# A change to a kernel

A Trainium2 kernel in raw Bass. Each change is traced through the code before it is run; then its result is given, and at the end why.

## The inputs

From the reference program:

~~~python
kernel_name = 'mk_perceiver_d1_seqx_r4_40e0aa'
~~~

The reference program's inputs, by name, type and shape:

~~~text
x: float32 [64, 32, 512]
ctx_512: float32 [64, 257, 128]
L0_xattn_Wq: float32 [2048, 512]
L0_xattn_w_kc_q: float32 [16, 128, 384]
L0_xattn_w_kc_kv: float32 [16, 128, 128]
L0_xattn_W_qr: float32 [16, 384, 64]
L0_xattn_W_kr: float32 [16, 128, 64]
L0_xattn_Wo: float32 [512, 2048]
L0_attn_basis_q: float32 [64, 512]
L0_attn_phase_q: float32 [512, 64]
L0_attn_amp_q: float32 [512, 64]
L0_attn_basis_k: float32 [64, 512]
L0_attn_phase_k: float32 [512, 64]
L0_attn_amp_k: float32 [512, 64]
L0_attn_basis_v: float32 [64, 512]
L0_attn_phase_v: float32 [512, 64]
L0_attn_amp_v: float32 [512, 64]
L0_attn_basis_o: float32 [64, 512]
L0_attn_phase_o: float32 [512, 64]
L0_attn_amp_o: float32 [512, 64]
L0_ffn_amp_w: float32 [512, 512]
L0_ffn_amp_b: float32 [512]
L0_ffn_ph_w: float32 [512, 512]
L0_ffn_ph_b: float32 [512]
L0_ffn_ent_w: float32 [2, 512, 2048]
L0_ffn_ent_b: float32 [2, 2048]
L0_ffn_ent_pw: float32 [2, 2048, 512]
L0_ffn_ent_pb: float32 [2, 512]
L0_ffn_path_w: float32 [2, 2, 512, 512]
L0_ffn_path_b: float32 [2, 2, 512]
L0_ffn_phase: float32 [2, 2, 512]
L0_ffn_ln3_g: float32 [2, 512]
L0_ffn_ln3_b: float32 [2, 512]
L0_ffn_ln4_g: float32 [2, 512]
L0_ffn_ln4_b: float32 [2, 512]
~~~

## The kernel

This version passes the check below. Parts that the changes do not touch are left out, as marked.

~~~python
from contextlib import ExitStack
import numpy as np
import concourse.bass as bass
from concourse import mybir
ALU = mybir.AluOpType
ACT = mybir.ActivationFunctionType
F32 = mybir.dt.float32
F32R = mybir.dt.float32r
AX_X = mybir.AxisListType.X
P = 128
B, S, D = 64, 32, 512
L, DC = 257, 128
H, K = 16, 128
# ... lines 14 to 16 left out
TILES = B * S // P
BT = P // S
CD, CQ, CF = D // P, DQ // P, FE // P
SG = 8
NSG = S // SG
HG = 4
EPS = 1e-5
PI = float(np.pi)
W_Q, W_KCQ, W_QR, W_QR2, W_KR, W_KV, W_O, W_ALL = np.cumsum([0, D, DQ, CQ * R, CQ * R, P, P, D]).tolist()
def wait(engine, sem, value):
    if isinstance(value, int) and value <= 0:
        return
    engine.wait_ge(sem, value)
def repeat(engine, count, body):
    body(0)
    with engine.Fori(1, count) as i:
        body(i)
def repeat_to_last(engine, count, body):
    body(0)
    with engine.Fori(1, count - 1) as i:
        body(i)
    body(count - 1, final=True)
def multiply_parts(nc, out, left, right, start, stop):
    nc.tensor.matmul(out, left[0], right[0], start=start, stop=False)
    nc.tensor.matmul(out, left[0], right[1], start=False, stop=False)
# ... lines 42 to 58 stand in the diff
        used = []
        def sem(name):
# ... lines 61 to 74 stand in the diff
            return part[:, :, :, bass.ds(t * BT, BT)].rearrange("p c s b -> p c b s")
# ... lines 76 to 107 stand in the diff
                for u in range(4):
                    pe.wait_ge(normed, 4 * i + u + 1)
                    wait(pe, stored, 4 * i + u - 1)
                    for c in range(CD):
                        last = nc.tensor.transpose(flipped[:, u % 2, c * P:(c + 1) * P], xn[:, u, c * P:(c + 1) * P], ident[:])
                    last.then_inc(turned, 1)
# ... lines 114 to 131 stand in the diff
        sb = lambda n, s: ctx.enter_context(nc.sbuf_tensor(n, s, F32))
        used = []
        def sem(name):
            handle = ctx.enter_context(nc.semaphore(name))
            used.append(handle.num)
            return handle
        pair = lambda n, s: [ctx.enter_context(nc.sbuf_tensor(f"{n}_{part}", s, F32R)) for part in ("high", "low")]
        w = sb("b_w", [P, HG, W_ALL])
        w_parts = pair("b_w_parts", [P, 2, W_QR])
        table = sb("b_table", [P, 2, CQ, S])
        rot = sb("b_rot", [P, 2, CQ, SG, R])
        rot_parts = pair("b_rot_parts", [P, 2, CQ, SG, R])
        sin_part = sb("b_sin_part", [P, 2, CQ, SG, R])
        q_sb = sb("b_q", [P, 2, SG * B])
        m_sb = sb("b_m", [P, 2, SG * R])
        qr_sb = sb("b_qr", [R, 2, SG * B])
        w_vo = sb("b_w_vo", [P, 2, D])
        staged = sb("b_staged", [P, 2, B, HG // 2, S])
        ps = ctx.enter_context(nc.psum_tensor("b_ps", [P, 8, D], F32))
        w_loaded = [sem(f"b_w_loaded{u}") for u in range(HG)]
        staged_out = [sem(f"b_staged_out{u}") for u in range(2)]
        w_vo_out = [sem(f"b_w_vo_out{u}") for u in range(2)]
# ... lines 154 to 157 left out
        a_done, a_stored = sem("b_a_done"), sem("b_a_stored")
# ... lines 159 to 161 left out
        STEPS = HG * NSG
        TURNS = H // HG
        LAST = TURNS * STEPS
# ... lines 165 to 167 left out
        def a_count(i, hh, g):
            return (NSG + 1) * (HG * i + hh) + g + 1
        @block.sync
        def _(sp):
            def load(i, hh):
                wait(sp, qc_done, NSG * (HG * (i - 1) + hh + 1))
                sp.dma_start(w[:, hh], packed[bass.ds(HG * i + hh, 1)].rearrange("h p n -> p (h n)")).then_inc(w_loaded[hh], 16)
            def store(i, pair):
                sp.wait_ge(qc_stored, STEPS * i + (pair + 1) * STEPS // 2)
                sp.dma_start(q_out[:, :, bass.ds((2 * i + pair) * HG // 2 * S, HG // 2 * S)],
                             staged[:, pair].rearrange("p b h s -> p b (h s)")).then_inc(staged_out[pair], 16)
            def store_weights(i, hh):
                sp.wait_ge(a_stored, a_count(i, hh, NSG))
                sp.dma_start(w_vo_dram[:, bass.ds(HG * i + hh, 1)].rearrange("p h n -> p (h n)"), w_vo[:, hh % 2]).then_inc(w_vo_out[hh % 2], 16)
            sp.dma_start(table[:], rope_q).then_inc(table_loaded, 16)
            for hh in range(HG):
                load(0, hh)
            with sp.Fori(0, TURNS - 1) as i:
                for pair in range(2):
                    for hh in (2 * pair, 2 * pair + 1):
                        store_weights(i, hh)
                        load(i + 1, hh)
                    store(i, pair)
            for pair in range(2):
                for hh in (2 * pair, 2 * pair + 1):
                    store_weights(TURNS - 1, hh)
                store(TURNS - 1, pair)
            for pair in range(2):
                sp.wait_ge(staged_out[pair], 16 * TURNS)
                sp.wait_ge(w_vo_out[pair], 16 * 2 * TURNS)
        def rotated(engine, out, hh, g, column, which):
# ... lines 199 to 201 left out
            return engine.tensor_tensor(out, weight.to_broadcast(shape), angle.to_broadcast(shape), ALU.mult)
# ... lines 203 to 205 left out
            def body(i):
                for hh, g, m in turn_steps:
                    n = STEPS * i + m
                    if g == 0:
                        pool.wait_ge(w_loaded[hh], 16 * (i + 1))
                    wait(pool, rot_summed, n - 1)
                    rotated(nc.gpsimd, sin_part[:, m % 2], hh, g, W_QR2, 1).then_inc(sin_ready, 1)
            repeat(pool, TURNS, body)
        @block.vector
        def _(dve):
            def store_m(n, slot):
                dve.wait_ge(m_done, n + 1)
                wait(dve, qr_done, n - 1)
                nc.vector.tensor_copy(m_sb[:, slot], ps[:, 2 + slot]).then_inc(m_stored, 1)
# ... lines 220 to 228 left out
            def add_sin_part(n, m):
                dve.wait_ge(sin_ready, n + 1)
                dve.wait_ge(cos_ready, n + 1)
                nc.vector.tensor_tensor(rot[:, m % 2], rot[:, m % 2], sin_part[:, m % 2], ALU.add).then_inc(rot_summed, 1)
# ... lines 233 to 236 left out
            def body(i, final=False):
                first = isinstance(i, int) and i == 0
                for hh, g, m in turn_steps:
                    n = STEPS * i + m
                    more = not (final and m == STEPS - 1)
                    if more:
                        cos_part(i + (m + 1) // STEPS, n + 1, (m + 1) % STEPS)
                    if m or not first:
                        store_m(n - 1, (m - 1) % 2)
                    dve.wait_ge(rot_rounded, n + 1)
                    low_part(nc, rot_parts[1][:, m % 2], rot[:, m % 2], rot_parts[0][:, m % 2]).then_inc(rot_ready, 1)
                    if more:
                        add_sin_part(n + 1, (m + 1) % 2)
                    if g == 2 and not (final and hh == HG - 1):
                        split_weights(HG * i + hh + 1, (hh + 1) % HG)
# ... lines 252 to 254 left out
        def _(pe):
            def project_query(i, hh, g):
                if g == 0:
                    pe.wait_ge(w_split, HG * i + hh + 1)
                wait(pe, a_stored, a_count(i, hh, g) - 2)
# ... lines 260 to 271 left out
            def output_weight(i, hh):
                pe.wait_ge(a_stored, a_count(i, hh, NSG) - 2)
                nc.tensor.matmul(ps[:, (hh + NSG) % 2], w[:, hh, W_KV:W_KV + P], w[:, hh, W_O:W_O + D],
                                 start=True, stop=True).then_inc(a_done, 1)
            def reduce_query(n, m, i):
                hh, g = (m % STEPS) // NSG, m % NSG
                pe.wait_ge(m_stored, n + 1)
                pe.wait_ge(a_stored, a_count(i if m >= 0 else i - 1, hh, g))
# ... lines 280 to 290 left out
            def body(i):
                first = isinstance(i, int)
                for hh, g, m in turn_steps:
                    n = STEPS * i + m
                    project_query(i, hh, g)
                    product_m(n, m, hh)
                    if g == NSG - 1:
                        output_weight(i, hh)
                    if m >= 2 or not first:
                        carry_query(n - 2, m - 2)
                    if m >= 1 or not first:
                        reduce_query(n - 1, m - 1, i)
# ... lines 303 to 307 left out
        def _(act):
            def store_qr(n, m):
                act.wait_ge(qr_done, n + 1)
                wait(act, qc_done, n - 1)
                nc.scalar.activation(qr_sb[:, m % 2], ps[0:R, 4 + m % 2], ACT.Copy).then_inc(qr_stored, 1)
            def store_qc(n, m):
# ... lines 314 to 316 left out
                nc.scalar.activation(out, ps[:, 6 + m % 2].rearrange("p (s b) -> p s b", s=SG), ACT.Copy).then_inc(qc_stored, 1)
            def round_weights(i, head, hh):
                act.wait_ge(w_loaded[hh], 16 * (i + 1))
                wait(act, m_done, NSG * (head - 1))
                nc.scalar.activation(w_parts[0][:, hh % 2], w[:, hh, 0:W_QR], ACT.Copy).then_inc(w_rounded, 1)
            def round_rotated(n, m):
                act.wait_ge(rot_summed, n + 1)
                wait(act, m_done, n - 1)
                nc.scalar.activation(rot_parts[0][:, m % 2], rot[:, m % 2], ACT.Copy).then_inc(rot_rounded, 1)
            round_weights(0, 0, 0)
            round_rotated(0, 0)
            def body(i, final=False):
                first = isinstance(i, int) and i == 0
                for hh, g, m in turn_steps:
# ... lines 331 to 333 left out
                    nc.scalar.activation(q_sb[:, m % 2], ps[:, (hh + g) % 2], ACT.Copy).then_inc(a_stored, 1)
                    if g == NSG - 1:
# ... lines 336 to 338 left out
                        nc.scalar.activation(w_vo[:, hh % 2], ps[:, (hh + NSG) % 2], ACT.Copy).then_inc(a_stored, 1)
# ... lines 340 to 354 left out
def cross_attention(nc, cache_t, rope_kv, x, q_dram, w_vo_dram, x1, stat, ident, left_counted):
    with ExitStack() as ctx:
        sb = lambda n, s, dtype=F32: ctx.enter_context(nc.sbuf_tensor(n, s, dtype))
        pair = lambda n, s: [sb(f"{n}_{part}", s, F32R) for part in ("high", "low")]
        sem = lambda n: ctx.enter_context(nc.semaphore(n))
        CH = H // HG
        STEPS = BT * CH
# ... lines 362 to 370 left out
        total = sb("c_total", [P, 4])
# ... lines 372 to 378 left out
        scratch = sb("c_scratch", [P, D])
        row_sum, neg_mean, squares = (sb(f"c_{n}", [P, 1]) for n in ("row_sum", "neg_mean", "squares"))
# ... lines 381 to 385 left out
        table_loaded, x_loaded = sem("c_table_loaded"), sem("c_x_loaded")
# ... lines 387 to 389 left out
        scored, peaked, exped, normed = sem("c_scored"), sem("c_peaked"), sem("c_exped"), sem("c_normed")
        turned, et_stored, mix_done, mix_stored = sem("c_turned"), sem("c_et_stored"), sem("c_mix_done"), sem("c_mix_stored")
# ... lines 392 to 394 left out
        centred, squared, kept = sem("c_centred"), sem("c_squared"), sem("c_kept")
# ... lines 396 to 398 left out
        x_tiles = x.rearrange("(t p) d -> t p d", p=P)
# ... lines 400 to 402 left out
            def body(i):
                for u in range(BT):
                    b = BT * i + u
                    wait(sp, rotated_, b - BT + 1)
                    at = bass.ds(b, 1)
                    sp.dma_start(raw[:, u], cache_t[at].rearrange("b d l -> d (b l)")).then_inc(raw_loaded[u], 16)
                    half = DC // 2
                    for lo, hi in ((0, half), (half, 0)):
                        sp.dma_start(swapped[lo:lo + half, u], cache_t[at, hi:hi + half].rearrange("b d l -> d (b l)")).then_inc(raw_loaded[u], 16)
                    wait(sp, scored, CH * (b - BT + 1))
                    sp.dma_start(q[:, u], q_in[at].rearrange("b d x -> d (b x)")).then_inc(q_loaded[u], 16)
                sp.dma_start(x1[:, bass.ds(i, 1)].rearrange("p t d -> p (t d)"),
                             x_tiles[bass.ds(i, 1)].rearrange("t p d -> p (t d)")).then_inc(x_loaded, 16)
# ... lines 416 to 421 left out
            def body(i):
                for u in range(BT):
                    b = BT * i + u
                    pool.wait_ge(raw_loaded[u], 48 * (i + 1))
                    nc.gpsimd.tensor_tensor(part[:, 0], raw[:, u], table[:, 0], ALU.mult).then_inc(pool_chained, 1)
                    nc.gpsimd.tensor_tensor(part[:, 1], swapped[:, u], table[:, 1], ALU.mult).then_inc(pool_chained, 1)
                    pool.wait_ge(pool_chained, 2 * b + 2)
                    wait(pool, scored, CH * (b - BT + 1))
                    wait(pool, kv_turned, b - BT + 1)
                    nc.gpsimd.tensor_tensor(kv_t[:, u], part[:, 0], part[:, 1], ALU.add).then_inc(rotated_, 1)
                    pool.wait_ge(rotated_, b + 1)
            repeat(pool, TILES, body)
        @block.vector
        def _(dve):
# ... lines 436 to 440 left out
            def normalise(n, j):
                k = j % 4
                dve.wait_ge(exped, n + 1)
                nc.vector.reciprocal(inverse[:, k:k + 1], total[:, k:k + 1]).then_inc(dve_chained, 1)
                dve.wait_ge(dve_chained, n + 1)
                nc.vector.tensor_scalar(e[:, k], e[:, k], inverse[:, k:k + 1], None, ALU.mult).then_inc(normed, 1)
# ... lines 447 to 460 left out
            def body(i):
                first = isinstance(i, int)
                for j in range(STEPS):
                    n = STEPS * i + j
                    find_peak(n, j)
                    if j or not first:
                        normalise(n - 1, j - 1)
                    if j in stores:
                        back, u = stores[j]
                        if not (first and back):
                            store_mixed(i - back, u)
                    if j == 13 and not first:
                        add_out(i - 1)
                    if j == 15 and not first:
                        keep_moments(i - 1)
                    if first and j % CH == 3:
                        k = j // CH
                        dve.wait_ge(w_vo_rounded, k + 1)
                        low_part(nc, w_vo[1][:, 4 * k:4 * k + 4], w_vo_raw[:], w_vo[0][:, 4 * k:4 * k + 4]).then_inc(w_vo_split, 1)
# ... lines 480 to 489 left out
        def _(act):
            def exponential(n, j):
# ... lines 492 to 494 left out
                nc.scalar.activation(e[:, k], sc_ps[:, j % 2, 0:L], ACT.Exp, bias=peak[:, k:k + 1],
                                     accum_out=total[:, k:k + 1]).then_inc(exped, 1)
# ... lines 497 to 551 left out
        def _(pe):
            def score(n, b, t, j):
                u, c = j // CH, j % CH
                if c == 0:
                    pe.wait_ge(q_loaded[u], 16 * (t + 1))
                    pe.wait_ge(rotated_, b + 1)
                wait(pe, exped, n - 1)
                nc.tensor.matmul(sc_ps[:, j % 2, 0:L], q[:, u, c * P:(c + 1) * P], kv_t[:, u],
                                 start=True, stop=True).then_inc(scored, 1)
# ... lines 561 to 591 left out
            def body(i, first=False, final=False):
                for j in range(STEPS):
                    n, u = STEPS * i + j, j // CH
                    if not (final and j >= STEPS - 2):
                        ahead = (j + 2) % STEPS
                        t = i + (j + 2) // STEPS
                        score(n + 2, BT * t + ahead // CH, t, ahead)
                    if j % CH == 0:
                        turn_kv(BT * i + u, u)
                    if j in shares and not first:
                        project(i - 1, shares[j])
                    if j % CH == 2 and (j > CH or not first):
                        mix(BT * i + u - 1, (u - 1) % BT)
                    if j or not first:
                        turn_weights(n - 1, (j - 1) % STEPS)
# ... lines 607 to 615 left out
def root_deviations(nc, stat, eps, name):
    with nc.semaphore(f"{name}_rooted") as rooted, nc.semaphore(f"{name}_inverted") as inverted, nc.Block() as block:
        @block.scalar
        def _(act):
            nc.scalar.activation(stat[:, 1], stat[:, 1], ACT.Sqrt, bias=eps[:], scale=1.0 / D).then_inc(rooted, 1)
        @block.vector
        def _(dve):
            dve.wait_ge(rooted, 1)
            nc.vector.reciprocal(stat[:, 1], stat[:, 1]).then_inc(inverted, 1)
            dve.wait_ge(inverted, 1)
# ... lines 626 to 631 left out
def holo_weights(nc, amp_nat, phase_nat, basis_t, basis_o, amp_o, phase_o, half_pi, basis, score_w, value_w, out_w):
    with ExitStack() as ctx:
        sb = lambda n, s: ctx.enter_context(nc.sbuf_tensor(n, s, F32))
        sem = lambda n: ctx.enter_context(nc.semaphore(n))
# ... lines 636 to 640 left out
        ps = ctx.enter_context(nc.psum_tensor("h_ps", [P, 8, 512], F32))
# ... lines 642 to 656 left out
        def _(dve):
# ... lines 658 to 667 left out
            for n, step in enumerate(steps):
                step().then_inc(stepped, 1)
                dve.wait_ge(stepped, n + 1)
            dve.wait_ge(cosined, 2)
            nc.vector.tensor_tensor(amp[:], amp[:], phase[:], ALU.mult).then_inc(weighed, 1)
# ... lines 673 to 675 left out
            nc.vector.tensor_scalar(score_w[:].rearrange("p (t r) j -> p r t j", r=4),
                                    ps[0:HARM, 0:4, 0:4 * HARM].rearrange("p r (t j) -> p r t j", t=4),
                                    float(np.float32(1.0) / np.sqrt(np.float32(HD))), None, ALU.mult).then_inc(kept, 1)
            dve.wait_ge(kept, 1)
        @block.scalar
        def _(act):
# ... lines 682 to 684 left out
            nc.scalar.activation(phase[:], phase[:], ACT.Sin, bias=half_pi[:], scale=-1.0).then_inc(cosined, 1)
# ... lines 686 to 708 left out
def self_attention(nc, x1, stat, basis, score_w, value_w, out_w, ident, loads):
    with ExitStack() as ctx:
        sb = lambda n, s: ctx.enter_context(nc.sbuf_tensor(n, s, F32))
        sem = lambda n: ctx.enter_context(nc.semaphore(n))
        HH = 16
        xn = sb("d_xn", [P, 2, D])
# ... lines 715 to 717 left out
        u_sb = sb("d_u", [P, 2, BT, HG, S])
        shifted = sb("d_shifted", [P, 2, HH, S])
        e = sb("d_e", [P, 2, HH, S])
        peak, total, inverse = (sb(f"d_{n}", [P, 2, HH]) for n in ("peak", "total", "inverse"))
# ... lines 722 to 724 left out
        scratch = sb("d_scratch", [P, D])
        row_sum, neg_mean, squares = (sb(f"d_{n}", [P, 1]) for n in ("row_sum", "neg_mean", "squares"))
        ps = ctx.enter_context(nc.psum_tensor("d_ps", [P, 8, D], F32))
        T_BANK, R_BANK, U_BANK, S_BANK, P_BANK, Z_BANK = 0, 1, 2, 4, 5, 6
        fetched, normed, turned, turned_out = sem("d_fetched"), sem("d_normed"), sem("d_turned"), sem("d_turned_out")
        reduced_done, reduced_out = sem("d_reduced_done"), sem("d_reduced_out")
        u_done, u_out_a, u_out_d = sem("d_u_done"), sem("d_u_out_a"), sem("d_u_out_d")
        scored, peaked, shifted_out, exped, summed, inverted, weighed = (
            sem(f"d_{n}") for n in ("scored", "peaked", "shifted_out", "exped", "summed", "inverted", "weighed"))
        e_turned, e_out_a, e_out_d = sem("d_e_turned"), sem("d_e_out_a"), sem("d_e_out_d")
        z_done, z_out_a, z_out_d = sem("d_z_done"), sem("d_z_out_a"), sem("d_z_out_d")
        ro_done, ro_out, out_done, added = sem("d_ro_done"), sem("d_ro_out"), sem("d_out_done"), sem("d_added")
        centred, squared, kept, cleared = sem("d_centred"), sem("d_squared"), sem("d_kept"), sem("d_cleared")
        TURNS = TILES // 2
# ... lines 739 to 741 left out
        def copy_blocks(engine, batches):
            for b in batches:
                at = slice(b * S, (b + 1) * S)
                out, in_ = e_t[at, :, at], ps[at, P_BANK].rearrange("p (h s) -> p h s", h=HH)
                last = nc.vector.tensor_copy(out, in_) if engine == "dve" else nc.scalar.activation(out, in_, ACT.Copy)
            return last
# ... lines 748 to 751 left out
        def _(pool):
            nc.gpsimd.memset(e_t[:], 0.0).then_inc(cleared, 1)
            nc.gpsimd.memset(keys[:], 0.0).then_inc(cleared, 1)
            def body(i):
                for v in range(2):
                    t = 2 * i + v
                    wait(pool, turned, t - 1)
                    nc.gpsimd.tensor_tensor(xn[:, v], row_of(t), stat[:, 0, bass.ds(t, 1)].to_broadcast([P, D]), ALU.add).then_inc(fetched, 1)
                    pool.wait_ge(fetched, t + 1)
                    nc.gpsimd.tensor_tensor(xn[:, v], xn[:, v], stat[:, 1, bass.ds(t, 1)].to_broadcast([P, D]), ALU.mult).then_inc(normed, 1)
            repeat(pool, TURNS, body)
        @block.tensor
        def _(pe):
            def turn_input(t, v):
                pe.wait_ge(normed, t + 1)
                wait(pe, turned_out, t)
                for c in range(CD):
                    last = nc.tensor.transpose(ps[:, T_BANK, c * P:(c + 1) * P], xn[:, v, c * P:(c + 1) * P], ident[:])
                last.then_inc(turned, 1)
            def reduce_input(t, v):
# ... lines 772 to 774 left out
                for m in range(2):
                    for c in range(CD):
                        last = nc.tensor.matmul(ps[:, R_BANK, m * P:(m + 1) * P], basis[:, c, m * P:(m + 1) * P], xn_t[:, c],
                                                start=c == 0, stop=c == CD - 1)
                last.then_inc(reduced_done, 1)
            def score_weights(t, v):
                pe.wait_ge(reduced_out, t + 1)
                wait(pe, u_out_a, t)
                wait(pe, u_out_d, t)
                for g in range(2):
                    for k in range(HG):
                        h = 8 * g + 2 * k
                        last = nc.tensor.matmul(ps[:, U_BANK + g, k * P:(k + 1) * P], score_w[:, h:h + 2].rearrange("p h j -> p (h j)"),
                                                reduced[0:HARM, v], start=True, stop=True)
                last.then_inc(u_done, 1)
            def score(t, v):
                pe.wait_ge(u_out_a, t + 1)
                pe.wait_ge(u_out_d, t + 1)
                wait(pe, shifted_out, t)
                out = ps[:, S_BANK].rearrange("p (g q b s) -> p g b q s", g=2, q=2, b=BT)
                for g in range(2):
                    for b in range(BT):
                        last = nc.tensor.matmul(out[:, g, b], u_sb[:, g, b].rearrange("p k s -> p (k s)"),
                                                keys[:, v, b].rearrange("p q s -> p (q s)"), start=True, stop=True)
                last.then_inc(scored, 1)
            def value_weights(t, v):
                wait(pe, z_out_a, t)
                wait(pe, z_out_d, t)
                for g in range(2):
                    last = nc.tensor.matmul(ps[:, Z_BANK + g], reduced[HARM:2 * HARM, v],
                                            value_w[HARM:2 * HARM, 8 * g:8 * g + 8].rearrange("p h j -> p (h j)"), start=True, stop=True)
                last.then_inc(z_done, 1)
            def turn_weights(t, v):
                pe.wait_ge(weighed, t + 1)
                wait(pe, added, t)
                for c in range(HG):
                    last = nc.tensor.transpose(ps[:, P_BANK, c * P:(c + 1) * P],
                                               e[:, v, 4 * c:4 * c + 4].rearrange("p b s -> p (b s)"), ident[:])
                last.then_inc(e_turned, 1)
            def mix(t):
                for done in (e_out_a, e_out_d, z_out_a, z_out_d):
                    pe.wait_ge(done, t + 1)
                for h in range(HH):
                    last = nc.tensor.matmul(ps[0:HARM, R_BANK, 2 * P:3 * P], z_sb[:, h], e_t[:, h], start=h == 0, stop=h == HH - 1)
                last.then_inc(ro_done, 1)
            def project(t):
                pe.wait_ge(ro_out, t + 1)
                nc.tensor.matmul(ps[:, P_BANK], ro_sb[:], out_w[:], start=True, stop=True).then_inc(out_done, 1)
            def step(t, v, first=False, last=False):
                if not last:
                    turn_input(t, v)
                if not first:
# ... lines 827 to 841 stand in the diff
            with pe.Fori(1, TURNS) as i:
                step(2 * i, 0)
                step(2 * i + 1, 1)
            step(TILES, 0, last=True)
        @block.vector
        def _(dve):
            def shift(t, v):
                scores = ps[:, S_BANK].rearrange("p (h s) -> p h s", h=HH)
                dve.wait_ge(scored, t + 1)
                nc.vector.tensor_reduce(peak[:, v], scores, AX_X, ALU.max).then_inc(peaked, 1)
                dve.wait_ge(peaked, t + 1)
                nc.vector.tensor_tensor(shifted[:, v], scores, peak[:, v].unsqueeze(2).to_broadcast([P, HH, S]),
                                        ALU.subtract).then_inc(shifted_out, 1)
            def weigh(t, v):
                dve.wait_ge(exped, t + 1)
                nc.vector.tensor_reduce(total[:, v], e[:, v], AX_X, ALU.add).then_inc(summed, 1)
                dve.wait_ge(summed, t + 1)
                nc.vector.reciprocal(inverse[:, v], total[:, v]).then_inc(inverted, 1)
                dve.wait_ge(inverted, t + 1)
# ... lines 861 to 877 stand in the diff
                                                   accum_out=row_sum[:]).then_inc(added, 1)
                    dve.wait_ge(added, t)
                    nc.vector.tensor_scalar(neg_mean[:], row_sum[:], -1.0 / D, None, ALU.mult).then_inc(centred, 1)
                    dve.wait_ge(squared, t)
                    nc.vector.tensor_copy(stat[:, 0, bass.ds(t - 1, 1)], neg_mean[:])
                    nc.vector.tensor_copy(stat[:, 1, bass.ds(t - 1, 1)], squares[:]).then_inc(kept, 1)
            dve.wait_ge(cleared, 1)
            step(0, 0, first=True)
            step(1, 1)
            with dve.Fori(1, TURNS) as i:
                step(2 * i, 0)
                step(2 * i + 1, 1)
            step(TILES, 0, last=True)
        @block.scalar
        def _(act):
            def step(t, v, first=False, last=False):
                if not last:
                    act.wait_ge(turned, t + 1)
# ... lines 896 to 903 stand in the diff
                if not last:
                    act.wait_ge(reduced_done, t + 1)
                    wait(act, scored, t - 1)
                    wait(act, z_done, t - 1)
                    nc.scalar.activation(reduced[:, v], ps[:, R_BANK, 0:P], ACT.Copy)
                    for parity in range(2):
# ... lines 910 to 922 stand in the diff
                    nc.scalar.activation(ro_sb[:], ps[0:HARM, R_BANK, 2 * P:3 * P], ACT.Copy).then_inc(ro_out, 1)
                    act.wait_ge(centred, t)
                    wait(act, kept, t - 1)
                    nc.scalar.activation(scratch[:], row_of(t - 1), ACT.Square, bias=neg_mean[:], accum_out=squares[:]).then_inc(squared, 1)
            act.wait_ge(cleared, 2)
            step(0, 0, first=True)
            step(1, 1)
            with act.Fori(1, TURNS) as i:
                step(2 * i, 0)
                step(2 * i + 1, 1)
            step(TILES, 0, last=True)
LAYERS, PW, QUARTERS = 2, 2, 4
KQ = CF // QUARTERS
class FoldLoads:
    def __init__(self, nc, ctx, ent_in, ent_out, path, columns):
        sb = lambda n, s: ctx.enter_context(nc.sbuf_tensor(n, s, F32))
        sem = lambda n: ctx.enter_context(nc.semaphore(n))
        self.ent_in, self.ent_out, self.path, self.columns = ent_in, ent_out, path, columns
        self.left = sb("f_left", [P, CF // 2, D])
        self.right = sb("f_right", [P, CF // 2, D])
        self.paths = sb("f_paths", [P, PW, CD, D])
        self.col = sb("f_col", [P, 8 * CD + LAYERS * CF])
        self.quarter_loaded = [sem(f"f_quarter_loaded{q}") for q in range(2)]
        self.paths_loaded, self.col_loaded = sem("f_paths_loaded"), sem("f_col_loaded")
# ... lines 947 to 956 left out
def fold_weights(nc, loads, path, rows, half_pi, ident, folded, bias, out_norm):
    PB, PH = LAYERS, LAYERS + LAYERS * PW
    with ExitStack() as ctx:
        sb = lambda n, s: ctx.enter_context(nc.sbuf_tensor(n, s, F32))
        sem = lambda n: ctx.enter_context(nc.semaphore(n))
# ... lines 962 to 969 left out
        ps = ctx.enter_context(nc.psum_tensor("f_ps", [P, CD, D], F32))
        bias_ps = ctx.enter_context(nc.psum_tensor("f_bias_ps", [P, 2 * LAYERS, D], F32))
        rows_loaded, summed = sem("f_rows_loaded"), sem("f_summed")
        chained, cosined, multiplied, quarter_used, copied, pool_chained = (
            sem(f"f_{n}") for n in ("chained", "cosined", "multiplied", "quarter_used", "copied", "pool_chained"))
        accumulated, spread, modulated, gained, rounded, split = (
            sem(f"f_{n}") for n in ("accumulated", "spread", "modulated", "gained", "rounded", "split"))
# ... lines 977 to 981 left out
        def _(sp):
            sp.dma_start(row[:].rearrange("p r d -> p (r d)"), rows.rearrange("(o r) d -> o (r d)", o=1).to_broadcast([P, NR * D])).then_inc(rows_loaded, 16)
            for l in range(LAYERS):
                for q in range(QUARTERS):
                    turn = QUARTERS * l + q
                    if turn >= 2:
                        sp.wait_ge(quarter_used, turn - 1)
                        sp.wait_ge(accumulated, (turn - 1) * KQ)
# ... lines 990 to 996 left out
        def _(pool):
            nc.gpsimd.memset(ones[:], 1.0).then_inc(pool_chained, 1)
            pool.wait_ge(modulated, 1)
            for l in range(LAYERS):
                pool.wait_ge(paths_loaded, 16 * (l + 1))
                for p in range(PW):
                    mod = row[:, PH + l * PW + p].unsqueeze(1).to_broadcast([P, CD, D])
                    nc.gpsimd.tensor_tensor(paths[:, p], paths[:, p], mod, ALU.mult).then_inc(pool_chained, 1)
# ... lines 1005 to 1007 left out
                nc.gpsimd.tensor_tensor(raw[:, 1], paths[:, 0], paths[:, 1], ALU.add).then_inc(summed, 1)
# ... lines 1009 to 1030 left out
        def _(act):
            act.wait_ge(chained, 5)
            nc.scalar.activation(turns, row[:, MODS], ACT.Abs).then_inc(cosined, 1)
            act.wait_ge(cosined, 1)
            nc.scalar.activation(row[:, MODS], turns, ACT.Sin, bias=half_pi[:], scale=-1.0).then_inc(cosined, 1)
            act.wait_ge(cosined, 2)
            for n, j in enumerate(STAGES):
                if j % 2 == 0:
                    act.wait_ge(quarter_used, QUARTERS * (j // 2 + 1))
                    for m in range(CD):
                        nc.scalar.activation(raw[:, 0, m], ps[:, m], ACT.Copy).then_inc(copied, 1)
                for m in range(CD):
                    act.wait_ge(gained, CD * n + m + 1)
                    nc.scalar.activation(folded[0][:, j, m], raw[:, j % 2, m], ACT.Copy).then_inc(rounded, 1)
        @block.vector
        def _(dve):
            count = [0]
            def link(instruction):
                count[0] += 1
                instruction.then_inc(chained, 1)
                dve.wait_ge(chained, count[0])
            def sum_entangled(l):
                for k in range(CF):
# ... lines 1054 to 1058 left out
                    step = (nc.vector.tensor_scalar(sum_, right[:, slot], at, None, ALU.mult) if k == 0 else
                            nc.vector.scalar_tensor_tensor(sum_, right[:, slot], at, sum_, ALU.mult, ALU.add))
                    step.then_inc(accumulated, 1)
                    dve.wait_ge(accumulated, l * CF + k + 1)
            def finish(j, n):
# ... lines 1064 to 1069 left out
                for m in range(CD):
# ... lines 1071 to 1074 left out
                    nc.vector.tensor_scalar(matrix[:, m], matrix[:, m], col[:, GAIN + j * CD + m:GAIN + j * CD + m + 1], None, ALU.mult).then_inc(gained, 1)
                for m in range(CD):
                    dve.wait_ge(rounded, CD * n + m + 1)
# ... lines 1078 to 1098 left out
            nc.vector.tensor_scalar(phases, phases, float(np.sqrt(2.0)), None, ALU.mult).then_inc(modulated, 1)
# ... lines 1100 to 1111 left out
def feed_forward(nc, x2, stat, gate_w, gate_b, folded, bias, out_norm, eps, half_pi, ident, out):
    with ExitStack() as ctx:
        sb = lambda n, s, dtype=F32: ctx.enter_context(nc.sbuf_tensor(n, s, dtype))
        pair = lambda n, s: [sb(f"{n}_{part}", s, F32R) for part in ("high", "low")]
        sem = lambda n: ctx.enter_context(nc.semaphore(n))
        G, STEPS = 4, 4
        UNITS, TURNS = G * STEPS, TILES // G
# ... lines 1119 to 1123 left out
        xn = sb("e_xn", [P, G, D])
# ... lines 1125 to 1128 left out
        total, neg_mean, squares, deviation, rstd = (sb(f"e_{n}", [P, G]) for n in ("total", "neg_mean", "squares", "deviation", "rstd"))
        scratch = sb("e_scratch", [P, D])
# ... lines 1131 to 1133 left out
        fetched, normed, x_turned, x_turned_out = sem("e_fetched"), sem("e_normed"), sem("e_x_turned"), sem("e_x_turned_out")
        gated, angled, folded_angle, sined, sigmad, h_ready = (
            sem(f"e_{n}") for n in ("gated", "angled", "folded_angle", "sined", "sigmad", "h_ready"))
        multiplied, biased, centred, squared, rooted, inverted, y_normed, y_turned, y_out = (
            sem(f"e_{n}") for n in ("multiplied", "biased", "centred", "squared", "rooted", "inverted", "y_normed", "y_turned", "y_out"))
        weights_rounded, weights_split, x_split, h_rounded, h_split, y_split = (
            sem(f"e_{n}") for n in ("weights_rounded", "weights_split", "x_split", "h_rounded", "h_split", "y_split"))
        gained, summed, stored = sem("e_gained"), sem("e_summed"), sem("e_stored")
# ... lines 1142 to 1149 left out
        def _(sp):
# ... lines 1151 to 1153 left out
            def body(i):
                sp.wait_ge(summed, G * (i + 1))
                sp.dma_start(out_tiles[bass.ds(i, 1)].rearrange("i p u d -> p (i u) d"), y[:]).then_inc(stored, 16)
            repeat(sp, TURNS, body)
            sp.wait_ge(stored, 16 * TURNS)
        @block.gpsimd
        def _(pool):
            nc.gpsimd.memset(minus_quarter[:], -PI / 4).then_inc(preset, 1)
            def normalise_tiles(i):
                for u in range(G):
                    t = G * i + u
                    wait(pool, x_turned, t - G + 1)
                    nc.gpsimd.tensor_tensor(xn[:, u], row_of(t), stat[:, 0, bass.ds(t, 1)].to_broadcast([P, D]), ALU.add).then_inc(fetched, 1)
                    pool.wait_ge(fetched, t + 1)
                    nc.gpsimd.tensor_tensor(xn[:, u], xn[:, u], stat[:, 1, bass.ds(t, 1)].to_broadcast([P, D]), ALU.mult).then_inc(normed, 1)
            def body(i, final=False):
                if not final:
                    normalise_tiles(i + 1)
                for u in range(G):
                    t = G * i + u
                    done = 2 * t
                    pool.wait_ge(y_normed, UNITS * i + MM + u + 1)
                    nc.gpsimd.tensor_tensor(y[:, u], y[:, u], out_norm[:, 0], ALU.mult).then_inc(gained, 1)
                    pool.wait_ge(gained, done + 1)
                    nc.gpsimd.tensor_tensor(y[:, u], y[:, u], out_norm[:, 1], ALU.add).then_inc(gained, 1)
# ... lines 1179 to 1233 left out
            def body(i, final=False):
                pe.wait_ge(x_split, G * (i + 1))
                for r in range(2 * CD):
                    gate(i, r)
                for q in range(UNITS):
                    multiply(i, q)
                    if 2 <= q < MM + 2:
                        turn_y(i, q - 2)
                    if q in next_inputs and not final:
                        for u in next_inputs[q]:
                            turn_input(G * (i + 1) + u, u, i)
# ... lines 1245 to 1297 left out
        def _(dve):
# ... lines 1299 to 1309 left out
            def normalise(i, q):
                u, n = q % G, UNITS * i + q
                dve.wait_ge(rooted, n + 1)
                nc.vector.reciprocal(rstd[:, u:u + 1], deviation[:, u:u + 1]).then_inc(inverted, 1)
                dve.wait_ge(inverted, n + 1)
                nc.vector.tensor_scalar(y[:, u], y[:, u], neg_mean[:, u:u + 1], rstd[:, u:u + 1], ALU.add, ALU.mult).then_inc(y_normed, 1)
# ... lines 1316 to 1352 left out
def perceiver_block(nc, x, cache_t, packed, rope_q, rope_kv, amp_nat, phase_nat, basis_t, basis_o, amp_o, phase_o,
# ... lines 1354 to 1356 left out
    with ExitStack() as ctx:
        sb = lambda n, s: ctx.enter_context(nc.sbuf_tensor(n, s, F32))
        ident = sb("ident", [P, P])
        stat = sb("stat", [P, 2, TILES])
        eps = sb("eps", [P, 1])
        half_pi = sb("half_pi", [P, 1])
        ready = ctx.enter_context(nc.semaphore("ident_ready"))
        with nc.Block() as block:
            @block.gpsimd
            def _(pool):
# ... lines 1367 to 1370 left out
                nc.gpsimd.affine_select(out=ident[:], in_=ident[:], compare_op=ALU.not_equal, fill=1.0,
                                        base=0, pattern=[[-1, P]], channel_multiplier=1).then_inc(ready, 1)
                pool.wait_ge(ready, 4)
        with ExitStack() as scope:
            x_t = [scope.enter_context(nc.sbuf_tensor(f"x_t_{part}", [P, CD, S, B], F32R)) for part in ("high", "low")]
# ... lines 1376 to 1382 left out
        bias, out_norm = sb("bias", [P, 4, D]), sb("out_norm", [P, 2, D])
# ... lines 1384 to 1448 left out
~~~

## The check

Each version is built for the chip and then run in the instruction-level simulator with its race detector on. The run must end, and the outputs must be finite and agree with the reference within bounds. A version can fail by a data race, a semaphore race, a deadlock, NaN or inf, wrong values, a read of memory that it has not written, or a refusal by the build. The simulator fills memory that was never written with NaN and refuses most reads of bytes that still belong to an earlier tile.

## Change 1, to the kernel above

~~~diff
--- before.py
+++ after.py
@@ -42,17 +42,6 @@
     return nc.tensor.matmul(out, left[1], right[0], start=False, stop=stop)
 def low_part(nc, low, value, high):
     return nc.vector.tensor_tensor(low, value, high.bitcast(F32), ALU.subtract)
-class Chain:
-    def __init__(self, engine, sem, per_turn=0):
-        self.engine, self.sem, self.per_turn, self.base, self.n = engine, sem, per_turn, 0, 0
-    def turn(self, i):
-        if not isinstance(i, int) or i > 0:
-            assert self.n == self.per_turn, self.n
-        self.base, self.n = i * self.per_turn, 0
-    def __call__(self, instruction):
-        self.n += 1
-        instruction.then_inc(self.sem, 1)
-        self.engine.wait_ge(self.sem, self.base + self.n)
 def normalise_input(nc, x, x_t, ident, eps):
     with ExitStack() as ctx:
         sb = lambda n, s: ctx.enter_context(nc.sbuf_tensor(n, s, F32))
@@ -61,14 +50,15 @@
             handle = ctx.enter_context(nc.semaphore(name))
             used.append(handle.num)
             return handle
-        xin = sb("a_xin", [P, 4, D])
+        xin = sb("a_xin", [P, 2, 4, D])
         xn = sb("a_xn", [P, 4, D])
         total, neg_mean, squares, deviation, rstd = (
-            sb(f"a_{n}", [P, 4]) for n in ("total", "neg_mean", "squares", "deviation", "rstd"))
+            sb(f"a_{n}", [P, 2, 4]) for n in ("total", "neg_mean", "squares", "deviation", "rstd"))
         scratch = sb("a_scratch", [P, D])
         flipped = ctx.enter_context(nc.psum_tensor("a_flipped", [P, 2, D], F32))
-        x_loaded = [sem(f"a_x_loaded{u}") for u in range(4)]
-        normed, turned, stored, chained = sem("a_normed"), sem("a_turned"), sem("a_stored"), sem("a_chained")
+        x_loaded = [[sem(f"a_x_loaded{w}{u}") for u in range(4)] for w in range(2)]
+        normed, turned, stored, chained, inverted = (
+            sem(f"a_{n}") for n in ("normed", "turned", "stored", "chained", "inverted"))
         centred, squared, rooted, rounded = sem("a_centred"), sem("a_squared"), sem("a_rooted"), sem("a_rounded")
         x_tiles = x.rearrange("(t p) d -> t p d", p=P)
         def placed(part, t):
@@ -76,32 +66,46 @@
         def by_batch(u):
             return flipped[:, u % 2].rearrange("p (c b s) -> p c b s", c=CD, b=BT)
         block = ctx.enter_context(nc.Block())
+        TURNS = TILES // 4
+        def in_pairs(engine, step):
+            step(0, 0, 0)
+            step(1, 1, 0)
+            with engine.Fori(1, TURNS // 2) as pair:
+                step(2 * pair, 0, pair)
+                step(2 * pair + 1, 1, pair)
+            step(TURNS, 0, TURNS // 2, last=True)
         @block.sync
         def _(sp):
-            def body(i):
+            def step(i, w, pair, last=False):
+                if last:
+                    return
                 for u in range(4):
-                    wait(sp, normed, 4 * i + u - 3)
-                    sp.dma_start(xin[:, u], x_tiles[bass.ds(4 * i + u, 1)].rearrange("t p d -> p (t d)")).then_inc(x_loaded[u], 16)
-            repeat(sp, TILES // 4, body)
+                    wait(sp, normed, 4 * (i - 2) + u + 1)
+                    sp.dma_start(xin[:, w, u], x_tiles[bass.ds(4 * i + u, 1)].rearrange("t p d -> p (t d)")).then_inc(x_loaded[w][u], 16)
+            in_pairs(sp, step)
         @block.vector
         def _(dve):
-            chain = Chain(dve, chained, 5)
-            def body(i):
-                chain.turn(i)
+            def step(i, w, pair, last=False):
+                if not last:
+                    for u in range(4):
+                        dve.wait_ge(x_loaded[w][u], 16 * (pair + 1))
+                        nc.vector.tensor_reduce(total[:, w, u:u + 1], xin[:, w, u], AX_X, ALU.add).then_inc(chained, 1)
+                    dve.wait_ge(chained, 4 * (i + 1))
+                    nc.vector.tensor_scalar(neg_mean[:, w], total[:, w], -1.0 / D, None, ALU.mult).then_inc(centred, 1)
+                if not isinstance(i, int) or i > 0:
+                    normalise(i - 1, 1 - w)
+            def normalise(i, w):
+                dve.wait_ge(rooted, i + 1)
+                nc.vector.reciprocal(rstd[:, w], deviation[:, w]).then_inc(inverted, 1)
+                dve.wait_ge(inverted, i + 1)
                 for u in range(4):
-                    dve.wait_ge(x_loaded[u], 16 * (i + 1))
-                    chain(nc.vector.tensor_reduce(total[:, u:u + 1], xin[:, u], AX_X, ALU.add))
-                nc.vector.tensor_scalar(neg_mean[:], total[:], -1.0 / D, None, ALU.mult).then_inc(centred, 1)
-                dve.wait_ge(rooted, i + 1)
-                chain(nc.vector.reciprocal(rstd[:], deviation[:]))
-                for u in range(4):
-                    wait(dve, turned, 4 * i + u - 3)
-                    nc.vector.tensor_scalar(xn[:, u], xin[:, u], neg_mean[:, u:u + 1], rstd[:, u:u + 1], ALU.add,
+                    wait(dve, turned, 4 * (i - 1) + u + 1)
+                    nc.vector.tensor_scalar(xn[:, u], xin[:, w, u], neg_mean[:, w, u:u + 1], rstd[:, w, u:u + 1], ALU.add,
                                             ALU.mult).then_inc(normed, 1)
                 for u in range(4):
                     dve.wait_ge(rounded, 4 * i + u + 1)
                     low_part(nc, placed(x_t[1], 4 * i + u), by_batch(u), placed(x_t[0], 4 * i + u)).then_inc(stored, 1)
-            repeat(dve, TILES // 4, body)
+            in_pairs(dve, step)
         @block.tensor
         def _(pe):
             def body(i):
@@ -114,18 +118,20 @@
             repeat(pe, TILES // 4, body)
         @block.scalar
         def _(act):
-            def body(i):
-                act.wait_ge(centred, i + 1)
-                for u in range(4):
-                    wait(act, squared, 4 * i + u)
-                    nc.scalar.activation(scratch[:], xin[:, u], ACT.Square, bias=neg_mean[:, u:u + 1],
-                                         accum_out=squares[:, u:u + 1]).then_inc(squared, 1)
-                act.wait_ge(squared, 4 * i + 4)
-                nc.scalar.activation(deviation[:], squares[:], ACT.Sqrt, bias=eps[:], scale=1.0 / D).then_inc(rooted, 1)
-                for u in range(4):
-                    act.wait_ge(turned, 4 * i + u + 1)
-                    nc.scalar.activation(placed(x_t[0], 4 * i + u), by_batch(u), ACT.Copy).then_inc(rounded, 1)
-            repeat(act, TILES // 4, body)
+            def step(i, w, pair, last=False):
+                if not last:
+                    act.wait_ge(centred, i + 1)
+                    for u in range(4):
+                        wait(act, squared, 4 * i + u)
+                        nc.scalar.activation(scratch[:], xin[:, w, u], ACT.Square, bias=neg_mean[:, w, u:u + 1],
+                                             accum_out=squares[:, w, u:u + 1]).then_inc(squared, 1)
+                    act.wait_ge(squared, 4 * i + 4)
+                    nc.scalar.activation(deviation[:, w], squares[:, w], ACT.Sqrt, bias=eps[:], scale=1.0 / D).then_inc(rooted, 1)
+                if not isinstance(i, int) or i > 0:
+                    for u in range(4):
+                        act.wait_ge(turned, 4 * (i - 1) + u + 1)
+                        nc.scalar.activation(placed(x_t[0], 4 * (i - 1) + u), by_batch(u), ACT.Copy).then_inc(rounded, 1)
+            in_pairs(act, step)
     return used
 def query_path(nc, packed, rope_q, x_t, w_vo_dram, q_dram):
     with ExitStack() as ctx:
@@ -827,15 +833,14 @@
                     value_weights(t - 1, 1 - v)
                 if not last:
                     reduce_input(t, v)
+                if not last:
+                    score_weights(t, v)
                 if not first:
                     turn_weights(t - 1, 1 - v)
                 if not last:
-                    score_weights(t, v)
+                    score(t, v)
                 if not first:
                     mix(t - 1)
-                if not last:
-                    score(t, v)
-                if not first:
                     project(t - 1)
             step(0, 0, first=True)
             step(1, 1)
@@ -861,17 +866,19 @@
                 nc.vector.tensor_tensor(e[:, v], e[:, v], inverse[:, v].unsqueeze(2).to_broadcast([P, HH, S]), ALU.mult).then_inc(weighed, 1)
             def step(t, v, first=False, last=False):
                 if not first:
-                    shift(t - 1, 1 - v)
                     dve.wait_ge(z_done, t)
                     wait(dve, ro_done, t - 1)
                     nc.vector.tensor_copy(z_sb[:, 0:8].rearrange("p h j -> p (h j)"), ps[:, Z_BANK]).then_inc(z_out_d, 1)
                     weigh(t - 1, 1 - v)
-                    dve.wait_ge(e_turned, t)
-                    copy_blocks("dve", (0, 1)).then_inc(e_out_d, 1)
                 if not last:
                     dve.wait_ge(u_done, t + 1)
                     wait(dve, scored, t)
                     nc.vector.tensor_copy(u_sb[:, 1], ps[:, U_BANK + 1].rearrange("p (k b s) -> p b k s", k=HG, b=BT)).then_inc(u_out_d, 1)
+                if not first:
+                    dve.wait_ge(e_turned, t)
+                    copy_blocks("dve", (0, 1)).then_inc(e_out_d, 1)
+                if not last:
+                    shift(t, v)
                 if not first:
                     dve.wait_ge(out_done, t)
                     nc.vector.scalar_tensor_tensor(row_of(t - 1), ps[:, P_BANK], 1.0, row_of(t - 1), ALU.mult, ALU.add,
@@ -896,8 +903,6 @@
                     wait(act, reduced_done, t)
                     nc.scalar.activation(xn_t[:], ps[:, T_BANK].rearrange("p (c x) -> p c x", c=CD), ACT.Copy).then_inc(turned_out, 1)
                 if not first:
-                    act.wait_ge(shifted_out, t)
-                    nc.scalar.activation(e[:, 1 - v], shifted[:, 1 - v], ACT.Exp).then_inc(exped, 1)
                     act.wait_ge(z_done, t)
                     wait(act, ro_done, t - 1)
                     nc.scalar.activation(z_sb[:, 8:16].rearrange("p h j -> p (h j)"), ps[:, Z_BANK + 1], ACT.Copy).then_inc(z_out_a, 1)
@@ -910,13 +915,16 @@
                         at = slice(parity * HARM, (parity + 1) * HARM)
                         last_key = nc.scalar.activation(keys[at, v, :, parity], ps[at, R_BANK, P:2 * P].rearrange("p (b s) -> p b s", b=BT), ACT.Copy)
                     last_key.then_inc(reduced_out, 1)
+                    act.wait_ge(u_done, t + 1)
+                    wait(act, scored, t)
+                    nc.scalar.activation(u_sb[:, 0], ps[:, U_BANK].rearrange("p (k b s) -> p b k s", k=HG, b=BT), ACT.Copy).then_inc(u_out_a, 1)
                 if not first:
                     act.wait_ge(e_turned, t)
                     copy_blocks("act", (2, 3)).then_inc(e_out_a, 1)
                 if not last:
-                    act.wait_ge(u_done, t + 1)
-                    wait(act, scored, t)
-                    nc.scalar.activation(u_sb[:, 0], ps[:, U_BANK].rearrange("p (k b s) -> p b k s", k=HG, b=BT), ACT.Copy).then_inc(u_out_a, 1)
+                    act.wait_ge(shifted_out, t + 1)
+                    wait(act, e_turned, t - 1)
+                    nc.scalar.activation(e[:, v], shifted[:, v], ACT.Exp).then_inc(exped, 1)
                 if not first:
                     act.wait_ge(ro_done, t)
                     wait(act, out_done, t - 1)
~~~

### Trace

1. Inventory, in the diff's order.
 - `Chain` is removed.
 - `normalise_input`: `xin` becomes [P,2,4,D] and the five statistics become [P,2,4]. `x_loaded` becomes 2x4 semaphores, and `inverted` is new.
 - `in_pairs` is added. The sync, vector and scalar bodies run through it, the vector and scalar ones one turn skewed. PE keeps its old body.
 - `self_attention` PE: `score_weights(t)` moves before `turn_weights(t-1)`, and `score(t)` before `mix(t-1)` (banks 2, 3, 4, 5, 1).
 - DVE: `shift` now handles tile t late in step t, and the `u_sb[:, 1]` copy moves ahead of `copy_blocks`.
 - ACT: the `u_sb[:, 0]` copy moves ahead of `copy_blocks`. Exp now handles tile t, with a new `wait(act, e_turned, t - 1)`.

2. Trips of `in_pairs`. TILES = 2048/128 = 16 and TURNS = 4. The calls are (0,0,0), (1,1,0), then `Fori(1, 2)` with pair = 1 giving (2,0,1) and (3,1,1), then (4,0,2,last). Four loads and four `normalise` calls (turns 0 to 3) result. `normalise(i - 1, 1 - w)` gives slots 0,1,0,1, matching the slot each turn was loaded in. PE still does 16 tiles.

3. Loads. `wait(sp, normed, 4 * (i - 2) + u + 1)`: for i=0 and 1 the values are at most 0 and are skipped. For i=2, u=0 it is 1, and for i=3, u=3 it is 8. Tile 4(i-2)+u is the former holder of `xin[:, w, u]`. Is the ACT Square reader of it also covered? `normalise` waits `rooted`, which ACT raises after `act.wait_ge(squared, 4 * i + 4)`, so every Square of that turn has completed. The reduces completed before `centred`, through `chained`.
 `x_loaded[w][u]` is waited at 16 for pair 0 and 32 for pair 1. The second DMA on one semaphore starts only after `normed`, hence after the first wait passed. Two DMAs never share it in flight, which is the hazard the Trainium skill's DMA page warns of.

4. Counts on DVE. `chained` now gets only the four reduces per turn, and the wait is 4, 8, 12, 16. `inverted` gets one per turn, waited at i+1. `neg_mean` is written by DVE and read by DVE in `normalise`. Does a wait sit between? The VectorE page says DRAIN alone does not make that safe. `dve.wait_ge(rooted, i + 1)` follows ACT's `centred` wait, so the write has completed. `rstd` is closed by `inverted`.

5. Slot reuse of the statistics. `total[:, 0]` is rewritten at turn 2. Its reader raised `centred` 1, and DVE passed `rooted` 1 before then. `neg_mean[:, 0]` at turn 2 was read by four `tensor_scalar` instructions of turn 0, whose `normed` leads to `turned`, `rounded` and the DVE wait on `rounded` 4. `deviation[:, 0]` is rewritten by ACT after `centred` 3, which DVE issues after `inverted` 1. `squares[:, 0]` is likewise behind `centred` 3, which is after `rooted` 1. `scratch` is serialised by `wait(act, squared, 4 * i + u)`.

6. `xn` and `flipped`. `wait(dve, turned, 4 * (i - 1) + u + 1)` equals the old 4i+u-3. PE writes bank u%2 for tile n after `stored` n-1, that is, after tile n-2's low part, which itself waited `rounded`. ACT waits `turned` n+1. ACT and DVE therefore meet a bank in turn.

7. Does the skew deadlock? In step 1, ACT needs `centred` 2, which DVE gives before `normalise(0)`. ACT raises `rooted` 2 and then waits `turned` 1. DVE has `rooted` 1 and raises `normed` 1 to 4. PE turns tiles 0 and 1, ACT rounds, DVE stores, and PE goes on with tiles 2 and 3. SP's turn-2 loads need `normed` 1 to 4, which arrive in that same step. In the last call ACT only rounds tiles 12 to 15 and DVE only normalises turn 3. No cycle.

8. Space and names. `xin` grows by 8 KiB beside `x_t` at 64 KiB, `xn` at 8 KiB and `scratch` at 2 KiB, which is well below the partition size. Five semaphores more go through `sem` into `used`. How `used` is cleared is left out. Whether any left-out line still names `Chain` cannot be seen; no printed remaining line does.

9. Attention, progress for middle step t=5. PE: turn 5, values 4, reduce 5, `score_weights` 5, `turn_weights` 4, `score` 5, `mix` 4, `project` 4.
 - `score_weights(5)` needs `reduced_out` 6 and `u_out` 5. ACT gives the first after the z copy, which needs `z_done` 5, already issued.
 - `turn_weights(4)` needs `weighed` 5. DVE gives it from `exped` 5, raised late in ACT's step 4. It also needs `added` 4, from DVE step 4.
 - `score(5)` needs `u_out_a` and `u_out_d` 6, both now ahead of `e_turned` waits, and `shifted_out` 5.
 - DVE then waits `e_turned` 5, copies, and shifts at `scored` 6. ACT copies its blocks and waits `shifted_out` 6. PE's `mix(4)` needs only `e_out` and `z_out` 5, all earlier than those waits. Then `ro_done`, `ro_out`, `out_done`, `added`, `centred`, `squared` follow in order.
 No cycle.

10. First and last trips. Step 0: PE does score 0, DVE copies `u_sb` and shifts 0, ACT raises `exped` 1. Step 1 weighs tile 0 with 1-v = 0. Step 16 does only tile 15, with `exped` 16 raised in step 15. Each of `scored`, `shifted_out` and `exped` reaches 16.

11. Is `e[:, v]` overwritten early by Exp(t)? Tile t-2 was its holder. PE's transposes of it raise `e_turned` to t-1, exactly the new wait, and `weighed` precedes them. `shifted[:, v]` was read by Exp(t-2), and DVE has passed `exped` t in `weigh(t-1)` before `shift(t)`. `peak[:, v]` is covered by the same wait.

12. Are PSUM banks and other buffers still guarded?
 - S_BANK: `score(t)` waits `shifted_out` t.
 - Banks 2 and 3: rewritten only after both `u_out` t.
 - `u_sb`: rewritten after `scored` t.
 - P_BANK: `turn_weights(t-1)` waits `added` t-1, and `project` follows `mix`, which waited both `e_out`. ACT and DVE read partitions 64-127 and 0-63. The Trainium skill's PSUM page allows different quadrants of one bank.
 - R_BANK: ACT reads `reduced` and `keys`, and PE has waited `reduced_out` t+1 before `mix(t-1)` writes it. `reduce_input(t+1)` follows `project(t-1)`, which waited `ro_out` t. The mix accumulation of 16 matmuls is not interleaved with any other start in that bank.
 - `e_t`: both engines waited `ro_done` t-1 in the same step before `copy_blocks`.
 - `keys[:, v]` and `reduced[:, v]` keep waits of `scored` t-1 and `z_done` t-1, each still naming tile t-2.

13. Weighing. No printed access is found unordered and no wait unreachable. The riskiest new access is Exp(t) into `e[:, v]`, closed by `wait(act, e_turned, t - 1)`; next is the reload of `xin`, closed by `normed` behind `rooted`. The residue is the left-out clearing of semaphores and any unseen use of `Chain`. The forecast is a pass.

Verdict before the run: it passes the check (chance of passing: 90 in 100).

### Result

The version passed the check.

## Why change 1 passed

A near version failed with a semaphore race:

~~~text
SemaphoreRace: DVE (I-109) waits for semaphore $101 a_x_loaded0 >= 16, which can be met by SP (I-75) (incremented it to 16) and also by SP (I-79) (incremented it to 32): on hardware the wait may pass after either.
~~~

From that version to this one:

~~~diff
--- before.py
+++ after.py
@@ -57,5 +57,5 @@
         scratch = sb("a_scratch", [P, D])
         flipped = ctx.enter_context(nc.psum_tensor("a_flipped", [P, 2, D], F32))
-        x_loaded = [sem(f"a_x_loaded{u}") for u in range(4)]
+        x_loaded = [[sem(f"a_x_loaded{w}{u}") for u in range(4)] for w in range(2)]
         normed, turned, stored, chained, inverted = (
             sem(f"a_{n}") for n in ("normed", "turned", "stored", "chained", "inverted"))
@@ -69,25 +69,25 @@
         TURNS = TILES // 4
         def in_pairs(engine, step):
-            step(0, 0)
-            step(1, 1)
+            step(0, 0, 0)
+            step(1, 1, 0)
             with engine.Fori(1, TURNS // 2) as pair:
-                step(2 * pair, 0)
-                step(2 * pair + 1, 1)
-            step(TURNS, 0, last=True)
+                step(2 * pair, 0, pair)
+                step(2 * pair + 1, 1, pair)
+            step(TURNS, 0, TURNS // 2, last=True)
         @block.sync
         def _(sp):
-            def step(i, w, last=False):
+            def step(i, w, pair, last=False):
                 if last:
                     return
                 for u in range(4):
                     wait(sp, normed, 4 * (i - 2) + u + 1)
-                    sp.dma_start(xin[:, w, u], x_tiles[bass.ds(4 * i + u, 1)].rearrange("t p d -> p (t d)")).then_inc(x_loaded[u], 16)
+                    sp.dma_start(xin[:, w, u], x_tiles[bass.ds(4 * i + u, 1)].rearrange("t p d -> p (t d)")).then_inc(x_loaded[w][u], 16)
             in_pairs(sp, step)
         @block.vector
         def _(dve):
-            def step(i, w, last=False):
+            def step(i, w, pair, last=False):
                 if not last:
                     for u in range(4):
-                        dve.wait_ge(x_loaded[u], 16 * (i + 1))
+                        dve.wait_ge(x_loaded[w][u], 16 * (pair + 1))
                         nc.vector.tensor_reduce(total[:, w, u:u + 1], xin[:, w, u], AX_X, ALU.add).then_inc(chained, 1)
                     dve.wait_ge(chained, 4 * (i + 1))
@@ -119,5 +119,5 @@
         @block.scalar
         def _(act):
-            def step(i, w, last=False):
+            def step(i, w, pair, last=False):
                 if not last:
                     act.wait_ge(centred, i + 1)
~~~

The place most easily broken is the load count in `normalise_input`. With two `xin` slots, SP's `wait(sp, normed, 4 * (i - 2) + u + 1)` gives -3 to 0 for turn 1, so it is skipped and turns 0 and 1 load with nothing between them. What keeps the wait exact is `.then_inc(x_loaded[w][u], 16)` paired with `dve.wait_ge(x_loaded[w][u], 16 * (pair + 1))`. Turns 0 and 1 raise different semaphores. On one semaphore, turn 2's load follows `normed`, which DVE raises only after passing turn 0's wait.

The near version raised `x_loaded[u]` in both turns. Its message says the wait for `a_x_loaded0 >= 16` can be met by I-75 or I-79. These are likely the u = 0 loads of turns 0 and 1, four DMAs apart.

The deciding rule comes from the message, and the Trainium skill's DMA page agrees: completions of two DMAs in flight on one semaphore can mix, so a wait that counts only one of them does not show which has landed; the page advises one semaphore per in-flight slot. In the kernel before the change, one `x_loaded[u]` was safe because `wait(sp, normed, 4 * i + u - 3)` held turn 1's load until turn 0's tile was normalised.

On a chip. No chip run of this version is shown, and a pass in the simulator leaves that open.

The trace in hindsight. The forecast was right. Step 3 decided it: it noted the skipped waits for turns 0 and 1, the separate `x_loaded[w][u]`, and the `normed` wait before the second DMA on one semaphore. Recounted: waits of 16 and 32 in each slot, five added semaphores, `xin` growth of 8 KiB, and `e_turned` at t-1 for the previous holder of `e[:, v]`. Step 13 ranked Exp(t) and the `xin` reload highest and did not name the load semaphores, although step 3 had closed them. Step 8 rested on left-out lines for the clearing of `used` and any other use of `Chain`; the pass settles both for the build and the simulator.

To carry over. When a DMA destination becomes double-buffered and the first two loads run unguarded, check that the two slots raise different semaphores, or that every increment a wait does not count is ordered after that wait or after the increments it counts.
